# A change to a kernel

A Trainium2 kernel in raw Bass. Each change is traced through the code before it is run; then its result is given, and at the end why.

## The inputs

The reference program's inputs, by name, type and shape:

~~~text
L0_attn_x: float32 [2, 1024, 128]
L0_attn_w_qkv: float32 [128, 384]
L0_attn_w_out: float32 [128, 128]
L0_attn_head_scales: float32 [8]
L0_ffn_norm1_w: float32 [128]
L0_ffn_norm2_w: float32 [128]
L0_ffn_Wq: float32 [128, 128]
L0_ffn_Wdkv: float32 [64, 128]
L0_ffn_Wuk: float32 [128, 64]
L0_ffn_Wuv: float32 [128, 64]
L0_ffn_Wo: float32 [128, 128]
L0_ffn_ln_g: float32 [64]
L0_ffn_ln_b: float32 [64]
L0_ffn_gate_w: float32 [4, 128]
L0_ffn_gate_b: float32 [4]
L0_ffn_W1: float32 [4, 512, 128]
L0_ffn_b1: float32 [4, 512]
L0_ffn_W2: float32 [4, 128, 512]
L0_ffn_b2: float32 [4, 128]
~~~

## The kernel

This version passes the check below. Parts that the changes do not touch are left out, as marked.

~~~python
import struct
from contextlib import ExitStack
import numpy as np
import concourse.bass as bass
from concourse import mybir
F32 = mybir.dt.float32
BF16 = mybir.dt.bfloat16
I32 = mybir.dt.int32
ALU = mybir.AluOpType
ACT = mybir.ActivationFunctionType
AX_X = mybir.AxisListType.X
P = 128
B, T, C = 2, 1024, 128
NT = B * T // P
TB = T // P
NB = B * T // 512
HG = 4
VW = 32
E, HID = 4, 512
HC = HID // P
LAT = 64
SLOTS = 3
VSLOTS = 2
PSLOTS = 4
PARTS = 3
NEG = -1.0e30
TWO_ONES = struct.unpack("<f", b"\x80\x3f\x80\x3f")[0]
LN_EPS, RMS_EPS = 1e-5, 1e-6
class Attention:
    def __init__(self, n, hd, products, scale):
        self.n, self.hd, self.products, self.scale = n, hd, products, scale
        self.heads = C // hd
        self.gb = self.heads // HG
        self.groups = B * self.gb
        self.gw = HG * hd
        self.kprod = len(products) * hd
PRODUCTS = [(0, 0), (0, 1), (1, 0), (1, 1), (0, 2), (2, 0)]
ATT = [Attention(0, 16, PRODUCTS, 16 ** -0.5), Attention(1, 8, PRODUCTS, 8 ** -0.5)]
HALF = P // 2
MAXIMA = 3
HEADS = [0, 2, 1, 3]
GROUPS = [(at, g) for at in ATT for g in range(at.groups)]
NF = len(GROUPS)
HALVED = range(ATT[0].groups + 1)
def exp_steps():
    out = []
    for qb in range(T // 512):
        for j in [*range(4 * qb, 4 * qb + 4), *range(4 * qb)]:
            lo = max(0, (j - 4 * qb) * P)
            out.append((qb, j, lo, 512 - lo, j >= 4 * qb))
    return out
STEPS = exp_steps()
NS = len(STEPS)
END = [max(s for s in range(NS) if STEPS[s][0] == qb) for qb in range(T // 512)]
def exp_units():
    out = []
    for s, (_, _, _, n, _) in enumerate(STEPS):
        nh = min(2, 512 // n)
        out += [(s, h, nh) for h in HEADS if h % nh == 0]
    return out
UNITS = exp_units()
NU = len(UNITS)
LAST_UNIT = [max(v for v in range(NU) if UNITS[v][0] == s) for s in range(NS)]
MASKED = [s for s in range(NS) if STEPS[s][4]]
NM = len(MASKED)
def max_units():
    out = []
    for i in range(TB):
        for c in range(i // 4 + 1):
            w = min(512, (i + 1) * P - 512 * c)
            nh = min(2, 512 // w)
            out += [(i, c, (h + 2) % HG, nh, w) for h in HEADS if h % nh == 0]
    return out
MAXES = max_units()
NX = len(MAXES)
NX0 = sum(m[0] < 4 for m in MAXES)
assert NX % 2 == 0 and NS % PSLOTS == 0
PVB = 4
BANKS = [0, 1, 2, 3, 5, 6, 7]
MOST = {"scores": 3, "row maxima": 4, "side": 3}
def split_block(M):
    n, b = M // 8, M // 4 % 2
    return n, b, M % 2, M // 2 % 2
def block_of(n, b, k, i):
    return 8 * n + 4 * b + 2 * i + k
# ... lines 86 to 88 left out
    for F in range(NF):
        passed, done = 0, {}
        for v, (st, _, nh) in enumerate(UNITS):
# ... lines 92 to 102 left out
MAX_AHEAD, MAX_LENGTH = 1.2, 0.9
def maxima_steps():
    out = []
    for F in range(NF):
        first = F - (MAX_AHEAD if F else 1.0)
        for u in range(NX):
            out.append((first + MAX_LENGTH * u / NX, ("max", F, u)))
        for q in ((0, 1) if F == 0 else (2,)):
            pos = first + MAX_LENGTH * (NX0 / NX if (F, q) == (0, 0) else 1)
            out += [(pos, (kind, F, q)) for kind in ("combine", "turnmax", "rows")]
    return out
def before_first(b, i):
    out = [("feed", "x", b, i), ("feat", "x", b, i)]
    for m in (block_of(0, b, 0, i), block_of(0, b, 1, i)):
        out += [("proj", m, 0), ("hi", m), ("r1", m), ("mid", m), ("lo", m), ("store", m)]
    return out + [("v_proj", 0, b, i), ("v_out", 0, b, i)]
def root(of, b, blocks):
    return [("root", of, b, blocks, 0), ("power", of, b, blocks), ("root", of, b, blocks, 1)]
def between(b, i):
    q = block_of(1, b, 0, i)
    k = block_of(1, b, 1, i)
    return [("feed", "att0", b, i), ("feat", "att0", b, i), ("y", 0, b, i), ("residual", 0, b, i), ("moments", 0, b, i),
            *root("x1", b, (i,)), ("hat0", b, i), ("feed", "hat0", b, i), ("feat", "hat0", b, i),
            ("latent", b, i), ("lat_copy", b, i), ("proj", q, 0), ("rotate", q, 0), ("lat_moments", b, i),
            *root("latent", b, (i,)), ("lat_norm", b, i), ("proj", q, 1), ("rotate", q, 1), ("rotated", q),
            ("lat_turn", b, i), ("lat_feat", b, i), ("hi", q), ("r1", q), ("mid", q), ("lo", q), ("store", q),
            ("proj", k, 0), ("rotate", k, 0), ("proj", k, 1), ("rotate", k, 1), ("rotated", k),
            ("hi", k), ("r1", k), ("mid", k), ("lo", k), ("store", k), ("v_proj", 1, b, i), ("v_out", 1, b, i), ("x1", b, i)]
def ready(b, i):
    return [("feed", "att1", b, i), ("feat", "att1", b, i), ("y", 1, b, i), ("residual", 1, b, i),
            ("square", b, i), ("square_sum", b, i), *root("rms1", b, (i,)), ("hat", b, i), ("x12", b, i),
            ("feed", "hat1", b, i), ("feat", "hat1", b, i), ("gate", b, i), ("pick", b, i)]
def experts(b, i):
    out = []
    for c in range(E * HC + 2):
        if c < E * HC:
            out += [("hidden", b, i, c), ("relu", b, i, c)]
        if c % HC == 1 and c > HC:
            e = c // HC - 1
            out += [("expert", b, i, e, t) for t in range(4)] + [("pick_up", b, i, e)]
    return out
def results(b, i):
    return [("moments", 2, b, i), *root("result", b, (i,)), ("layer_norm", 2, b, i), ("out", b, i)]
READER = {"feed": "feat", "y": "residual", "latent": "lat_copy", "lat_turn": "lat_feat", "v_proj": "v_out",
          "gate": "pick", "hidden": "relu", "expert": "pick_up"}
def spread(steps, first, last):
    return [(first + (last - first) * k / len(steps), s) for k, s in enumerate(steps)]
def halves_of_load(F):
    return (0, 1) if F in HALVED else (2,)
def wanted():
    out = [(pos, "attention", s) for pos, s in attention() + maxima_steps()]
    def add(stream, steps):
        out.extend((pos, stream, s) for pos, s in steps)
    for b in range(B):
# ... lines 157 to 162 left out
    for F in range(NF):
# ... lines 164 to 170 left out
FIRST = [[(-2.0, -1.5), (-1.6, -1.1)], [(-0.5, 0.0), (-0.1, 0.4)]]
BETWEEN = [[(1.2, 1.21), (2.0, 2.01)], [(3.4, 4.9), (4.1, 5.6)]]
READY = [[(7.4, 7.9), (8.1, 8.4)], [(11.4, 11.6), (12.1, 12.2)]]
RESULTS = [[(13.5, 13.6), (13.6, 13.7)], [(14.0, 14.1), (14.1, 14.2)]]
EXPERTS = [[(7.9, 9.7), (9.7, 11.4)], [(11.6, 13.0), (13.0, 14.0)]]
OWN_LANE = {"evac": "out of banks", "turn": "out of banks", "combine": "row maxima", "turnmax": "row maxima",
# ... lines 177 to 180 left out
def lane(stream, step):
    kind = step[0]
    if kind in ("max", "load"):
        return step[:4] if kind == "load" else step[:2]
    if kind in ("hi", "r1", "mid", "lo", "store"):
        return "split", step[1]
    if kind in ("proj", "rotate", "rotated", "v_proj", "v_out"):
        return OWN_LANE[kind], step[1] >= (8 if OWN_LANE[kind] == "projections" else 1)
    return OWN_LANE.get(kind, stream)
PE, DVE, ACTE, POOL, SP = "pe", "dve", "act", "pool", "sp"
HOP = 0.07
AFTER_ISSUE = {PE: 0.17, DVE: 0.0, ACTE: 0.0, POOL: 0.0, SP: 2.2}
URGENT = 0.6
FEED, BACKLOG = 0.2, 2.0
SP_IDLE = 5.0
def halves_of_array(step):
    if step[0] == "scores":
        at, h = GROUPS[step[1]][0], UNITS[step[2]][1]
    else:
        at, h = GROUPS[step[1]][0], MAXES[step[2]][2]
    return (0, 1) if at.n == 0 else (h // 2,)
COSTS = {"feed": (PE, 0.58), "feat": (ACTE, 0.6), "proj": (PE, 0.87), "rotate": (DVE, 0.7), "rotated": (POOL, 1.27),
         "hi": (ACTE, 0.62), "mid": (ACTE, 0.63), "store": (SP, 0.42), "v_proj": (PE, 1.14), "v_out": (ACTE, 0.6),
         "combine": (DVE, 0.3), "rows": (SP, 1.0), "mask": (POOL, 0.64), "evac": (ACTE, 0.6), "y": (PE, 1.14),
         "residual": (DVE, 0.7), "moments": (DVE, 1.85), "root": (DVE, 0.63), "power": (ACTE, 0.55), "hat0": (ACTE, 1.2), "x1": (POOL, 1.7),
         "latent": (PE, 0.97), "lat_copy": (ACTE, 0.38), "lat_moments": (DVE, 1.55), "lat_norm": (ACTE, 1.1),
         "lat_turn": (PE, 0.58), "lat_feat": (ACTE, 0.6), "square": (ACTE, 0.62), "square_sum": (DVE, 0.7),
         "hat": (POOL, 1.3), "x12": (POOL, 1.3), "gate": (PE, 0.95), "pick": (DVE, 2.1), "hidden": (PE, 1.0),
         "relu": (ACTE, 0.6), "expert": (PE, 1.15), "pick_up": (DVE, 1.4), "layer_norm": (DVE, 1.4), "out": (SP, 0.5),
         "copy_v": (POOL, 0.66), "pads": (POOL, 3.6), "ones": (POOL, 4.0), "halves": (POOL, 1.7), "weights": (SP, 5.2), "moe_weights": (SP, 1.1),
         "partners": (POOL, 2.4), "quiet": (PE, 0.0)}
def costs(step):
    kind = step[0]
    if kind == "scores":
        st, _, nh = UNITS[step[2]]
        cols = nh * STEPS[st][3]
        return [(PE, cols / 2400 + 0.01 * nh), (ACTE, 0.17 + cols / 1180)]
    if kind == "max":
        i, c, _, nh, w = MAXES[step[2]]
        masked = (512 * c + w == (i + 1) * P) * nh * (128 if GROUPS[step[1]][0].n == 0 else 192)
        return [(PE, (masked + nh * w) / 2400 + 0.01 * nh), (DVE, 0.1 + nh * w / 880)]
    if kind == "pv":
        return [(PE, 0.16 + 0.00165 * STEPS[step[2]][3])]
    if kind == "turn":
        return [(PE, 0.6), (DVE, 0.65)]
    if kind == "turnmax":
        return [(PE, 0.12), (DVE, 1.25)]
    if kind == "load":
        queue = POOL if step[1:3] == (0, 1) else SP
        return [(queue, 0.55 * len(PRODUCTS) if queue == POOL else 0.34 * len(PRODUCTS) * (1 + GROUPS[step[1]][0].n))]
    if kind == "b2_parts":
        return [(DVE, 3.0), (SP, 1.2)]
    if kind == "r1":
        return [(DVE, 0.7) if step[1] < 8 else (POOL, 1.17)]
    if kind == "lo":
        return [(DVE, 0.7) if step[1] < 4 else (POOL, 1.17)]
    if kind == "root" and step[4] == 0:
        return [(DVE, 0.4 if step[1] == "x1" else 0.2)]
    if kind == "root" and step[1] in ("x1", "latent"):
        return [(DVE, 0.95)]
    if kind == "expert" and step[4] == 0:
        return [(PE, 1.45)]
    return [COSTS[kind]]
START = {PE: 5.0, DVE: 6.5, ACTE: 1.0, POOL: 6.4, SP: 4.5}
X_READY = [4.5, 6.3, 7.0, 8.0]
LANDS_LATER = {"weights": 4.0, "moe_weights": 10.0, "store": 1.0}
POOL_LANDS = 4.0
# ... lines 248 to 282 left out
        at, g = GROUPS[a[0]]
        return [("v_out", at.n, g // at.gb, i) for i in range(2)] + [("pv", a[0] - VSLOTS, NS - 1)] * (a[0] >= VSLOTS)
    if kind == "load":
        F, k, half = a
        at, g = GROUPS[F]
# ... lines 288 to 294 left out
        F, u = a
# ... lines 296 to 305 left out
        F, v = a
# ... lines 307 to 312 left out
        F, st = a
# ... lines 314 to 388 left out
def user_of_bank(step):
    kind = step[0]
    if kind == "scores":
        return "scores"
    if kind in ("max", "turn", "turnmax"):
        return "row maxima"
    if kind == "proj" or kind in READER and not (kind == "expert" and step[4]):
        return "side"
    return None
def reader_of_bank(step):
    if step[0] == "proj":
        return ("r1", step[1]) if step[1] < 8 else ("rotate", step[1], step[2])
    return (READER[step[0]],) + step[1:4] if step[0] in READER else step
def order(wanted):
    lanes = {}
    for pos, stream, step in sorted(wanted, key=lambda e: e[0]):
# ... lines 405 to 447 left out
        at = max(times)
# ... lines 449 to 453 left out
    def kinds_left(step):
        if step[0] == "combine":
            F, q = step[1:]
            return emitted_max.get(F, 0) < (NX0 if q == 0 else NX)
        return False
    def choose(banks):
        able = [b for b in banks if b not in bank_reader or bank_reader[b] in end]
        return min(able, key=lambda b: end[bank_reader[b]] if b in bank_reader else -1.0) if able else None
    banks = [*BANKS, PVB]
    while any(lanes.values()):
        best = []
        for name, waiting in lanes.items():
            if not waiting:
                continue
            picks = [0]
            if name[0] == "max" and last_tile is not None:
                F = name[1]
                left = min(len(waiting), 6)
                same_half = [k for k in range(left) if (waiting[k][1][2] < NX0) == (waiting[0][1][2] < NX0)]
                picks = [k for k in same_half if last_tile not in halves_of_array(waiting[k][1])][:1] or [0]
            for k in picks:
                at = ready(waiting[k][1], banks)
                if at is not None:
                    best.append((at[0], waiting[k][0], name, k, at[1]))
        _, pos, name, k, at = min(best, key=lambda x: max(x[0], 0.0) + URGENT * x[1])
        step = lanes[name].pop(k)[1]
        out.append(step)
        kind, time = step[0], at
# ... lines 482 to 495 left out
        for k, (engine, cost) in enumerate(costs(step)):
# ... lines 497 to 521 left out
SCHEDULE, ENDS, BANK_OF, FREED_BY = order(wanted())
MAX_ORDER = [[s[2] for s in SCHEDULE if s[:2] == ("max", F)] for F in range(NF)]
def plan():
    nth, turn_of, seen = {}, {}, {}
    for s in SCHEDULE:
        kind = s[0]
        seen[kind] = seen.get(kind, 0) + 1
        assert s not in nth
        nth[s] = seen[kind]
        if kind == "feed" and s[1][:3] == "att":
            assert ("turn", ATT[0].groups * int(s[1][3]) + ATT[int(s[1][3])].gb * (s[2] + 1) - 1, s[3]) in nth, s
        if kind in ("max", "turn", "turnmax"):
            turn_of[s] = len(turn_of) + 1
    return nth, turn_of
NTH, TURN_OF = plan()
STEP_KINDS = sorted({s[0] for s in SCHEDULE})
def nth(*step):
    return NTH[step]
def build(nc, a, out):
    ctx = ExitStack()
    with ctx:
        def sb(name, shape, dt=F32):
            return ctx.enter_context(nc.sbuf_tensor(name, shape, dt))
        def sem(name):
            return ctx.enter_context(nc.semaphore(name))
        ps = ctx.enter_context(nc.psum_tensor("ps", [P, 8, 512], F32))
        ident = sb("ident", [P, P])
        identb = sb("identb", [P, P], BF16)
        identx = sb("identx", [P, P], BF16)
        cmask = sb("cmask", [P, 2, P], BF16)
        cmaskx = sb("cmaskx", [P, 2, P], BF16)
        w_qkv = sb("w_qkv", [P, 3 * C])
        w_out = sb("w_out", [P, C])
        hs = sb("hs", [P, 8])
        sign = sb("sign", [P, 8, 3])
        geo = sb("geo", [P, 8, 3])
        geot = sb("geot", [P, 8])
        geou = sb("geou", [P, 8])
        wk = sb("wk", [P, C])
        norm_w = sb("norm_w", [P, 2])
        wq2 = sb("wq2", [P, 2, C])
        wdkv = sb("wdkv", [P, LAT])
        wuk = sb("wuk", [P, 2, C])
        wuv = sb("wuv", [P, C])
# ... lines 566 to 602 left out
        mparts = sb("mparts", [P, SLOTS, HG, TB, 2])
# ... lines 604 to 611 left out
        scr = [[nc.dram_tensor(f"scr{n}{k}", [3, B, C, T], BF16, kind="Internal").ap() for k in "qk"]
               for n in range(2)]
        done = {k: sem("done_" + k) for k in STEP_KINDS if k not in (
            "scores", "max", "store", "load", "rows", "out", "quiet", "weights", "moe_weights", "turn", "turnmax",
            "b2_parts", "combine")}
# ... lines 617 to 620 left out
        dchain, gchain = sem("dchain"), sem("gchain")
        wk_made, b2_split, b2_moved = sem("wk_made"), sem("b2_split"), sem("b2_moved")
        scored, exped = sem("scored"), sem("exped")
        given, taken = sem("given"), sem("taken")
# ... lines 625 to 632 left out
        def queries(F, more, h, lo, n):
            at = GROUPS[F][0]
            if at.n == 0:
                first = HG * 512 * (lo // 512) + h * 512 + lo % 512
                return qs[0:P - MAXIMA + more, F % SLOTS, first:first + n]
            base, first = HALF * (h // 2), h % 2 * T + lo
            return qs[base:base + HALF - MAXIMA + more, F % SLOTS, first:first + n]
        def keys(F, more, h, lo, n):
            at = GROUPS[F][0]
            if at.n == 0:
                return ks[0:P - MAXIMA + more, F % SLOTS, h, lo:lo + n]
            base = HALF * (h // 2)
            return ks[base:base + HALF - MAXIMA + more, F % SLOTS, h % 2, lo:lo + n]
        def loaded(F, i):
            return sum((16, 32, 64)[(G > 0) + (GROUPS[G][0].n == 1)] * len(PRODUCTS) for G in range(F % SLOTS, F + 1, SLOTS)
                       if i == 0 or G in HALVED)
        def rows_value(F):
            return 48 * (F + 1) + 48 * max(0, F + 1 - ATT[0].groups)
        def maxima_of(F, q):
            cols, place = (HG * TB, F % SLOTS) if q == 2 else (HG * TB // 2, (SLOTS, 0)[q])
            return cols, place, F + 1 + (q > 0)
        def stored_value(M):
            return 16 * (M // PARTS + 1)
        def scores_at(F, v):
            s, _, nh = UNITS[v]
            bank = ps[:, BANK_OF["scores", F, v], 0:nh * STEPS[s][3]]
            return bank.rearrange("p (h n) -> p h n", h=nh)
        def turn_bank(*step):
            return ps[:, BANK_OF[step], :]
        def maxes_at(F, u):
            _, _, _, nh, w = MAXES[u]
            return turn_bank("max", F, u)[:, 0:nh * w].rearrange("p (h w) -> p h w", h=nh)
        def by_group(at, b):
            return vall[:, b * T:(b + 1) * T].rearrange("p (g i w) -> p g i w", g=at.gb, i=TB)
        def root_rows(of, t):
            rows = {"x1": slice(0, 2), "result": slice(0, 1), "latent": slice(1, 2), "rms1": slice(1, 2)}[of]
            return (rstd[:, rows.start + k:rows.stop + k, t] for k in (0, 2, 4))
        def side(*step):
            return ps[:, BANK_OF[step], :]
        def tiles(t, b, i):
            return t[:, block_tiles(b, i), :]
        def block_tiles(b, i):
            return slice(TB * b + 4 * i, TB * b + 4 * i + 4)
        def columns(b, i):
            return slice(b * T + i * 512, b * T + i * 512 + 512)
        def load(queue, F, k, half):
            at, g = GROUPS[F]
            for i in ((half,), (half,), (0, 1))[half]:
                M = block_of(at.n, g // at.gb, k, i)
                queue.wait_ge(stored[M % PARTS], stored_value(M))
            if ("ones", F) in NTH:
                queue.wait_ge(done["ones"], 4 * nth("ones", F))
            elif F >= SLOTS:
                queue.wait_ge(scored, (F - SLOTS + 1) * NU)
            cols = (slice(0, T // 2), slice(T // 2, T), slice(0, T))[half]
            for j, pair in enumerate(at.products):
                src = scr[at.n][k][pair[k]].rearrange("b c t -> (b c) t")[g * at.gw:(g + 1) * at.gw, cols]
                if at.n == 1:
                    for pair_of in range(2):
# ... lines 692 to 694 left out
                        heads = src[pair_of * at.gw // 2:(pair_of + 1) * at.gw // 2, :]
                        queue.dma_start(to, heads.rearrange("(h d) t -> d h t", d=at.hd)).then_inc(qk_in[F % SLOTS][half % 2], 16)
                    continue
                part = slice(j * at.hd, (j + 1) * at.hd)
                if k == 1:
                    to = ks[part, F % SLOTS, :, cols]
                else:
                    to = qs[part, F % SLOTS, (slice(0, HG * 512), slice(HG * 512, HG * T), slice(0, HG * T))[half]]
                    to = to.rearrange("p (h t) -> p h t", h=HG)
                queue.dma_start(to, src.rearrange("(h d) t -> d h t", d=at.hd)).then_inc(
                    k_first[half] if (F, k) == (0, 1) else qk_in[F % SLOTS][half % 2], 16)
        @block.sync
        def _(sp):
            x_view = a["x"].rearrange("b (t p) c -> p (b t) c", p=P)
            for n in range(NB):
                sp.dma_start(x0[:, 4 * n:4 * n + 4, :], x_view[:, 4 * n:4 * n + 4, :]).then_inc(x_in[n], 16)
                if n == 0:
                    sp.dma_start(w_qkv[:, :], a["w_qkv"]).then_inc(wqkv_in, 16)
                    sp.dma_start(hs[:, :], a["hs"]).then_inc(geo_in, 16)
                    sp.dma_start(sign[:, :, :], a["sign"].rearrange("p (h j) -> p h j", j=3)).then_inc(geo_in, 16)
            def weights():
                for dst, src in [(w_out[:, :], "w_out"), (wq2[:, 0, :], "WqT"), (wdkv[:, :], "WdkvT"),
                                 (wuk[0:LAT, 0, :], "WukT"), (wuv[0:LAT, :], "WuvT"), (wo[:, :], "WoT"),
                                 (norm_w[:, 0:1], "norm1"), (norm_w[:, 1:2], "norm2"),
                                 (ln_gb[:, 0:1], "ln_g"), (ln_gb[:, 1:2], "ln_b"),
                                 (gate_w[:, :], "gateT"), (gate_b[:, :], "gate_b")]:
                    sp.dma_start(dst, a[src]).then_inc(w_in, 16)
                sp.dma_start(b2, a["b2"]).then_inc(b2_in, 16)
                sp.dma_start(cos[:, :], a["cos"]).then_inc(cs_in, 16)
                sp.dma_start(sin[:, :], a["sin"]).then_inc(cs_in, 16)
            def moe_weights():
                for dst, src in [(w1[:, :], "W1T"), (w2[:, :, :], "W2T"), (b1[:, :], "b1T")]:
                    sp.dma_start(dst, a[src]).then_inc(moe_in, 16)
            def move_b2():
                sp.wait_ge(b2_split, 3)
                for p in range(3):
                    sp.dma_start(b2p[p:p + 1, :], b2s[:, p, :]).then_inc(b2_moved, 16)
            def store(M):
                n, b, k, i = split_block(M)
                sp.wait_ge(done["lo"], nth("lo", M))
                dst = scr[n][k][:, b, :, i * 512:(i + 1) * 512]
                sp.dma_start(dst.rearrange("a c t -> c a t"), parts[:, M % PARTS, :, :]).then_inc(stored[M % PARTS], 16)
            def rows(F, q):
# ... lines 738 to 741 left out
                for p in range(3):
# ... lines 743 to 749 left out
                    if q == 2:
                        to = to.rearrange("a (c x) -> a c x", c=2)
                    sp.dma_start(to, src).then_inc(rows_in if q else rows_first, 16)
            o_view = out.rearrange("b (t p) c -> p (b t) c", p=P)
            for kind, *args in SCHEDULE:
# ... lines 755 to 772 left out
        def _(pool):
            pool.memset(ident[:, :], 0.0).then_inc(gchain, 1)
            pool.memset(identb[:, :], 0.0).then_inc(gchain, 1)
            pool.memset(cmask[:, :, :], 0.0).then_inc(gchain, 1)
            pool.wait_ge(gchain, 3)
            for t in (ident, identb):
                pool.affine_select(out=t[:, :], in_=t[:, :], compare_op=ALU.not_equal, fill=1.0,
                                   base=0, pattern=[[-1, P]], channel_multiplier=1).then_inc(made, 1)
            pool.affine_select(out=cmask[:, :, :], in_=cmask[:, :, :], compare_op=ALU.is_ge, fill=NEG,
                               base=0, pattern=[[0, 2], [-1, P]], channel_multiplier=1).then_inc(made, 1)
            pool.memset(mparts[:, :, :, 0:4, 1], -3.0e38).then_inc(made, 1)
            pool.memset(vs[:, :, :, :], 0.0).then_inc(made, 1)
            pool.wait_ge(made, 5)
# ... lines 786 to 792 left out
            pool.wait_ge(made, 10)
            before = [made, 10]
            def halves_of(slot, part, n):
                return (ks[part, slot, :, :].rearrange("p h t -> p (h t)")[:, 0:n].bitcast(F32),
                        qs[part, slot, 0:n].bitcast(F32))
            def pads(slot):
                pool.wait_ge(*before)
                keys32, queries32 = halves_of(slot, slice(96, P), HG * T)
                pool.memset(keys32, TWO_ONES).then_inc(done["pads"], 1)
                pool.memset(queries32, 0.0).then_inc(done["pads"], 1)
                pool.wait_ge(done["pads"], 2 * nth("pads", slot))
            def halves():
                pool.wait_ge(*before)
                pool.memset(identx[:, :], 0.0).then_inc(gchain, 1)
                pool.memset(cmaskx[:, :, :], 0.0).then_inc(gchain, 1)
                pool.wait_ge(gchain, 5)
                for first, base in ((0, HALF), (HALF, 0)):
                    part = slice(first, first + HALF)
                    pool.affine_select(out=identx[part, :], in_=identx[part, :], compare_op=ALU.not_equal, fill=1.0,
                                       base=base, pattern=[[-1, P]], channel_multiplier=1).then_inc(done["halves"], 1)
                    pool.affine_select(out=cmaskx[part, :, :], in_=cmaskx[part, :, :], compare_op=ALU.is_ge, fill=NEG,
                                       base=base, pattern=[[0, 2], [-1, P]], channel_multiplier=1).then_inc(done["halves"], 1)
                pool.wait_ge(done["halves"], 4)
            def partners():
                pool.wait_ge(w_in, 16 * 12)
                half = ATT[1].hd // 2
                for w in (wq2, wuk):
                    own = w[:, 0, :].rearrange("p (h d) -> p h d", d=2 * half)
                    pair = w[:, 1, :].rearrange("p (h d) -> p h d", d=2 * half)
                    pool.tensor_scalar(pair[:, :, 0:half], own[:, :, half:2 * half], -1.0, None, ALU.mult).then_inc(done["partners"], 1)
                    pool.tensor_copy(pair[:, :, half:2 * half], own[:, :, 0:half]).then_inc(done["partners"], 1)
            def ones(F):
                pool.wait_ge(scored, (F - SLOTS + 1) * NU)
                pool.wait_ge(*before)
                for first in (32, HALF + 32):
                    keys32, queries32 = halves_of(F % SLOTS, slice(first, first + 32), 2 * T)
                    pool.memset(keys32, TWO_ONES).then_inc(done["ones"], 1)
                    pool.memset(queries32, 0.0).then_inc(done["ones"], 1)
                pool.wait_ge(done["ones"], 4 * nth("ones", F))
            def copy_v(F):
                at, g = GROUPS[F]
                b = g // at.gb
                pool.wait_ge(done["v_out"], nth("v_out", at.n, b, 1))
                if F >= VSLOTS:
                    pool.wait_ge(done["pv"], nth("pv", F - VSLOTS, NS - 1))
                dst = vs[:, F % VSLOTS, :, :].rearrange("p t (h v) -> p t h v", v=VW)[:, :, :, 1:1 + at.hd]
                src = by_group(at, b)[:, g % at.gb, :, :].rearrange("p i (h d) -> p i h d", h=HG)
                pool.tensor_copy(dst, src).then_inc(done["copy_v"], 1)
            def mask(F, s):
                p = pr[:, s % PSLOTS, :, 0:P]
                pool.wait_ge(exped, nth("scores", F, LAST_UNIT[s]))
                pool.affine_select(out=p, in_=p, compare_op=ALU.is_ge, fill=0.0, base=0,
                                   pattern=[[0, HG], [1, P]], channel_multiplier=-1).then_inc(done["mask"], 1)
            for step in SCHEDULE:
                kind, *args = step
                if kind == "load" and args[:2] == [0, 1]:
                    load(pool, *args)
                    continue
                if kind == "pads":
                    pads(*args)
                elif kind == "halves":
                    halves()
                    before[:] = [done["halves"], 4]
                    continue
                elif kind == "partners":
                    partners()
                elif kind == "ones":
                    ones(*args)
                elif kind == "copy_v":
                    copy_v(*args)
                elif kind == "mask":
                    mask(*args)
                elif kind == "rotated":
                    M, = args
                    pool.wait_ge(done["rotate"], nth("rotate", M, 1))
                    if M > 8:
                        pool.wait_ge(done["r1"], nth("r1", M - 1))
                    pool.tensor_tensor(rope[:, 2, :], rope[:, 0, :], rope[:, 1, :], ALU.add).then_inc(done["rotated"], 1)
                elif kind == "r1" and args[0] >= 8:
                    M, = args
# ... lines 873 to 876 left out
                elif kind == "lo" and args[0] >= 4:
                    M, = args
# ... lines 879 to 898 left out
                elif kind == "x12":
                    b, i = args
                    pool.wait_ge(done["hat"], nth("hat", b, i))
                    pool.tensor_tensor(tiles(x0, b, i), tiles(x0, b, i), tiles(x1, b, i), ALU.add).then_inc(done["x12"], 1)
                else:
                    continue
                before[:] = [done[kind], {"ones": 4, "pads": 2, "partners": 4}.get(kind, 1) * nth(*step)]
        @block.tensor
        def _(pe):
            def wait_bank(*step):
                if step in FREED_BY:
                    reader = FREED_BY[step]
                    if reader[0] == "scores":
                        pe.wait_ge(exped, nth(*reader))
                    elif reader in TURN_OF:
                        pe.wait_ge(taken, TURN_OF[reader])
                    else:
                        pe.wait_ge(done[reader[0]], nth(*reader))
            def maxima(F, u):
                i, c, h0, nh, w = MAXES[u]
                bank = maxes_at(F, u)
                if F == 0 and u == MAX_ORDER[F][0]:
                    pe.wait_ge(made, 10)
                if u == MAX_ORDER[F][NX0] and F in HALVED:
                    pe.wait_ge(qk_in[F % SLOTS][1], loaded(F, 1))
                    if F == 0:
                        pe.wait_ge(k_first[1], 16 * len(ATT[0].products))
                if u == MAX_ORDER[F][0]:
                    if ("pads", F) in NTH:
                        pe.wait_ge(done["pads"], 2 * nth("pads", F))
                    pe.wait_ge(qk_in[F % SLOTS][0], loaded(F, 0))
                    if F == 0:
                        pe.wait_ge(k_first[0], 16 * len(ATT[0].products))
                    if F == ATT[0].groups:
                        pe.wait_ge(done["halves"], 4)
                wait_bank("max", F, u)
                diagonal = 512 * c + w == (i + 1) * P
                if diagonal and GROUPS[F][0].n == 0:
                    pe.matmul(bank[:, :, w - P:w], identb[:, :], cmask[:, 0:nh, :], start=True, stop=False,
                              skip_group_check=True)
                elif diagonal:
                    own = slice(HALF * (h0 // 2), HALF * (h0 // 2) + HALF)
                    low, high = ((identb, cmask), (identx, cmaskx))[::-1 if h0 // 2 else 1]
                    pe.matmul(bank[:, :, w - P:w], low[0][own, :], low[1][own, 0:nh, :], start=True, stop=False,
                              skip_group_check=True)
                    pe.matmul(bank[:, :, w - HALF:w], high[0][own, :], high[1][own, 0:nh, HALF:P], start=False, stop=False,
                              skip_group_check=True)
                for h in range(nh):
                    last = pe.matmul(bank[:, h, :], queries(F, 0, h0 + h, i * P, P),
                                     keys(F, 0, h0 + h, 512 * c, w),
                                     start=not diagonal, stop=True, skip_group_check=True)
                last.then_inc(given, 1)
            def scores(F, v):
                st, h0, nh = UNITS[v]
                qb, j, lo, n, _ = STEPS[st]
                wait_bank("scores", F, v)
# ... lines 955 to 967 left out
            def weigh(F, st):
                qb, j, lo, n, diagonal = STEPS[st]
                wait_bank("pv", F, st)
                if st == 0:
                    pe.wait_ge(done["copy_v"], nth("copy_v", F))
                if j == 4 * qb and (F or qb):
                    pe.wait_ge(done["evac"], nth("evac", F, qb) - 1)
# ... lines 975 to 982 left out
            def turn(F, q):
                pe.wait_ge(done["evac"], nth("evac", F, q))
                wait_bank("turn", F, q)
                bank = turn_bank("turn", F, q)
                for t in range(4):
                    last = pe.transpose(bank[:, t * P:(t + 1) * P], ot[:, q, t * P:(t + 1) * P], ident[:, :])
                last.then_inc(given, 1)
            def turn_max(F, q):
                n, place, nth_split = maxima_of(F, q)
                pe.wait_ge(combined, nth_split)
                wait_bank("turnmax", F, q)
                pe.transpose(turn_bank("turnmax", F, q)[0:n, 0:P], nmax[:, place, 0:n], ident[:, :]).then_inc(given, 1)
            def feed(src, b, i):
# ... lines 996 to 998 left out
                elif src[:3] == "att":
                    at = ATT[int(src[3])]
                    F = GROUPS.index((at, at.gb * (b + 1) - 1))
                    pe.wait_ge(taken, TURN_OF["turn", F, i])
                    tile = [att[:, 4 * i + t, b * C:(b + 1) * C] for t in range(4)]
                elif src == "hat0":
# ... lines 1005 to 1030 left out
            def by_tiles(step, src, weight, width=C):
                wait_bank(*step)
                for t in range(4):
                    last = pe.matmul(side(*step)[:, t * width:(t + 1) * width], src[:, t * P:(t + 1) * P], weight,
                                     start=True, stop=True)
                last.then_inc(done[step[0]], 1)
            def expert(b, i, e, t):
                to = side("expert", b, i, e, t)[:, t * P:(t + 1) * P]
                wait_bank("expert", b, i, e, t)
                pe.wait_ge(done["relu"], nth("relu", b, i, e * HC + HC - 1))
                if t == 0:
                    pe.matmul(side("expert", b, i, e, 0).rearrange("p (t c) -> p t c", c=C), ones3[0:3, :],
                              b2p[0:3, e * C:(e + 1) * C].unsqueeze(1).broadcast_to([PARTS, 4, C]),
                              start=True, stop=False, skip_group_check=True)
                for c in range(HC):
                    last = pe.matmul(to, hid[:, e % 2, c, t * P:(t + 1) * P], w2[:, e * HC + c, :],
                                     start=False, stop=(c == HC - 1), skip_group_check=True)
                last.then_inc(done["expert"], 1)
            pe.wait_ge(made, 3)
            pe.wait_ge(wqkv_in, 16)
            for step in SCHEDULE:
# ... lines 1052 to 1104 left out
                elif kind == "quiet":
                    pe.wait_ge(exped, NF * NU)
                    pe.wait_ge(done["evac"], NF * 2)
                    pe.wait_ge(taken, len(TURN_OF))
        @block.scalar
        def _(act):
            act.preload_act_table_set("natural_log_exp_and_others")
            for step in SCHEDULE:
                kind, *args = step
                if kind == "scores":
# ... lines 1115 to 1119 left out
                    act.activation(pr[:, st % PSLOTS, h0:h0 + nh, 0:STEPS[st][3]], scores_at(F, v), ACT.Exp,
                                   scale=GROUPS[F][0].scale).then_inc(exped, 1)
                elif kind == "evac":
                    F, q = args
                    act.wait_ge(done["pv"], nth("pv", F, END[q]))
                    act.copy(ot[:, q, :], ps[:, PVB, :]).then_inc(done["evac"], 1)
                elif kind == "feat":
# ... lines 1127 to 1129 left out
                    if src[:3] == "hat":
                        act.wait_ge(w_in, 16 * 12)
                        act.activation(dst, bank, ACT.Identity, scale=norm_w[:, int(src[3]):int(src[3]) + 1]).then_inc(done["feat"], 1)
                    else:
                        act.copy(dst, bank).then_inc(done["feat"], 1)
                elif kind == "hi":
                    M, = args
# ... lines 1137 to 1145 left out
                elif kind == "mid":
                    M, = args
                    act.wait_ge(done["r1"], nth("r1", M))
                    act.copy(parts[:, M % PARTS, 1, :], rest[:, M % 2, :]).then_inc(done["mid"], 1)
                elif kind == "v_out":
# ... lines 1151 to 1153 left out
                    if n == 1:
                        F = ATT[0].gb * (b + 1) - 1
                        act.wait_ge(done["copy_v"], nth("copy_v", F))
                    bank = side("v_proj", n, b, i)
                    act.copy(by_group(at, b)[:, :, 4 * i:4 * i + 4, :],
                             bank.rearrange("p (i g w) -> p g i w", i=4, g=at.gb)).then_inc(done["v_out"], 1)
                elif kind == "square":
                    b, i = args
# ... lines 1162 to 1206 left out
        def _(dve):
            linked = [0]
            def link(ins):
                linked[0] += 1
                ins.then_inc(dchain, 1)
                dve.wait_ge(dchain, linked[0])
            def combine(F, q):
                n, place, _ = maxima_of(F, q)
                tiles_of = (slice(0, TB // 2), slice(TB // 2, TB), slice(0, TB))[q]
                last_unit = MAX_ORDER[F][(NX0 if q == 0 else NX) - 1]
                dve.wait_ge(taken, TURN_OF["max", F, last_unit])
                to = nmax[:, place, 0:n]
                if q == 2 and GROUPS[F][0].n == 0:
                    for half in range(2):
                        ins = dve.tensor_reduce(to[:, 16 * half:16 * half + 16].rearrange("p (h i) -> p h i", h=HG),
                                                mparts[:, F % SLOTS, :, 4 * half:4 * half + 4, :], AX_X, ALU.max, negate=True)
                    ins.then_inc(combined, 1)
                else:
                    dve.tensor_reduce(to.rearrange("p (h i) -> p h i", h=HG), mparts[:, F % SLOTS, :, tiles_of, :],
                                      AX_X, ALU.max, negate=True).then_inc(combined, 1)
            def split_max(F, q):
                n, place, nth_split = maxima_of(F, q)
                index = TURN_OF["turnmax", F, q]
                src, np = turn_bank("turnmax", F, q)[0:n, 0:P], nparts[0:n, place, :, :]
                dve.wait_ge(given, index)
                dve.tensor_copy(np[:, 0, :], src).then_inc(ns_hi, 1)
                dve.wait_ge(ns_hi, nth_split)
                dve.tensor_tensor(nrow[0:n, 0, :], src, np[:, 0, :], ALU.subtract).then_inc(taken, 1)
                dve.wait_ge(taken, index)
                dve.tensor_copy(np[:, 1, :], nrow[0:n, 0, :]).then_inc(ns_mid, 1)
                dve.wait_ge(ns_mid, nth_split)
                dve.tensor_tensor(np[:, 2, :], nrow[0:n, 0, :], np[:, 1, :], ALU.subtract).then_inc(np_ready, 1)
            def normalise(F, q):
                at, g = GROUPS[F]
                src = turn_bank("turn", F, q).rearrange("p (t h v) -> p t h v", t=4, h=HG)
                dve.wait_ge(given, TURN_OF["turn", F, q])
                dve.reciprocal(rc[:, q, :, :], src[:, :, :, 0]).then_inc(rc_done, 1)
                dve.wait_ge(rc_done, 2 * F + q + 1)
                dst = att[:, 4 * q:4 * q + 4, g * at.gw:(g + 1) * at.gw].rearrange("p i (h d) -> p i h d", h=HG)
                w = rc[:, q, :, :].unsqueeze(3).broadcast_to([P, 4, HG, at.hd])
                dve.tensor_tensor(dst, src[:, :, :, 1:1 + at.hd], w, ALU.mult).then_inc(taken, 1)
            def moments(src, to, tiles):
                for t in tiles:
                    last = dve.bn_stats(stats[:, t, :], src(t))
                link(last)
                for t in tiles:
                    last = dve.bn_aggr(to[:, t, :], stats[:, t, :])
                return last
# ... lines 1255 to 1281 left out
            def b2_parts():
                dve.wait_ge(b2_in, 16)
                dve.wait_ge(stored[2], stored_value(5))
                dve.tensor_copy(b2s[:, 0, :], b2).then_inc(b2_split, 1)
                dve.wait_ge(b2_split, 1)
                link(dve.tensor_tensor(b2r, b2, b2s[:, 0, :], ALU.subtract))
                dve.tensor_copy(b2s[:, 1, :], b2r).then_inc(b2_split, 1)
                dve.wait_ge(b2_split, 2)
                dve.tensor_tensor(b2s[:, 2, :], b2r, b2s[:, 1, :], ALU.subtract).then_inc(b2_split, 1)
            def pick(b, i):
# ... lines 1292 to 1294 left out
                link(dve.tensor_tensor(logit[:, t, :], gates, gate_b[:, :].unsqueeze(1).broadcast_to([P, 4, E]), ALU.add))
                link(dve.tensor_reduce(lmax[:, t], logit[:, t, :], AX_X, ALU.max))
                link(dve.tensor_tensor(eq[:, t, :], logit[:, t, :], lmax[:, t].unsqueeze(2).broadcast_to([P, 4, E]), ALU.is_equal))
                link(dve.tensor_copy(onehot[:, t, 0], eq[:, t, 0]))
                for e in range(1, E):
                    before = eq[:, t, 0] if e == 1 else used[:, e % 2, t]
                    link(dve.tensor_tensor(onehot[:, t, e], eq[:, t, e], before, ALU.is_gt))
                    if e < E - 1:
                        link(dve.tensor_tensor(used[:, (e + 1) % 2, t], before, eq[:, t, e], ALU.max))
                dve.engine_nop().then_inc(done["pick"], 1)
            dve.wait_ge(wqkv_in, 16)
            dve.wait_ge(geo_in, 32)
            first3 = w_qkv[:, C:2 * C].rearrange("p (h d) -> p h d", h=8)[:, :, 0:3]
            link(dve.tensor_copy(wk[:, :], w_qkv[:, C:2 * C]))
            link(dve.tensor_tensor(geo[:, :, :], first3, sign[:, :, :], ALU.mult))
            link(dve.tensor_reduce(geot[:, :], geo[:, :, :], AX_X, ALU.add))
            link(dve.tensor_tensor(geou[:, :], geot[:, :], hs[:, :], ALU.mult))
            link(dve.tensor_scalar(geot[:, :], geou[:, :], 1.0 / (3.0 * ATT[0].scale), None, ALU.mult))
            link(dve.tensor_tensor(geo[:, :, :], sign[:, :, :], geot[:, :].unsqueeze(2).broadcast_to([P, 8, 3]), ALU.mult))
            wk3 = wk[:, :].rearrange("p (h d) -> p h d", h=8)[:, :, 0:3]
            dve.tensor_tensor(wk3, first3, geo[:, :, :], ALU.add).then_inc(wk_made, 1)
            for step in SCHEDULE:
                kind, *args = step
                if kind == "max":
                    F, u = args
                    i, c, h0, nh, _ = MAXES[u]
                    if F == 0 and u == MAX_ORDER[F][0]:
                        dve.wait_ge(made, 7)
                    dve.wait_ge(given, TURN_OF["max", F, u])
                    dve.tensor_reduce(mparts[:, F % SLOTS, h0:h0 + nh, i, c], maxes_at(F, u),
                                      AX_X, ALU.max).then_inc(taken, 1)
                elif kind == "combine":
                    combine(*args)
                elif kind == "turnmax":
                    split_max(*args)
                elif kind == "turn":
                    normalise(*args)
                elif kind == "b2_parts":
                    b2_parts()
                elif kind == "r1" and args[0] < 8:
                    M, = args
                    dve.wait_ge(done["hi"], nth("hi", M))
                    if M >= 2:
# ... lines 1338 to 1340 left out
                elif kind == "lo" and args[0] < 4:
                    M, = args
# ... lines 1343 to 1345 left out
                elif kind == "residual":
                    n, b, i = args
                    x, to = ((x0, xn), (x1, x0))[n]
                    dve.wait_ge(done["y"], nth("y", n, b, i))
                    if n == 1:
                        dve.wait_ge(done["x1"], nth("x1", b, i))
                    dve.tensor_tensor(tiles(to, b, i), tiles(x, b, i), side("y", n, b, i).rearrange("p (t c) -> p t c", c=C),
                                      ALU.add).then_inc(done["residual"], 1)
                elif kind == "moments":
                    which, b, i = args
# ... lines 1356 to 1368 left out
                elif kind == "square_sum":
# ... lines 1370 to 1372 left out
                    dve.tensor_reduce(rstd[:, 5, t0:t0 + 4], feat[:, columns(b, i)].rearrange("p (t c) -> p t c", c=C),
                                      AX_X, ALU.add).then_inc(done["square_sum"], 1)
                elif kind == "root":
                    inverse_root(*args)
# ... lines 1377 to 1408 left out
OUT = ((B, T, C), "float32")
def shape_constants():
    half = ATT[1].hd // 2
    inv = (np.float32(1.0) / np.power(np.float32(10000.0), np.arange(half, dtype=np.float32) / np.float32(half))).astype(np.float32)
    angle = (np.arange(T, dtype=np.float32)[None, :] * inv[:, None]).astype(np.float32)
    angle = np.tile(angle, (C // half, 1))
    signs = np.array([[(i >> 2 & 1) * 2 - 1, (i >> 1 & 1) * 2 - 1, (i & 1) * 2 - 1] for i in range(8)], np.float32)
    return {"cos": np.cos(angle), "sin": np.sin(angle), "sign": np.tile(signs.reshape(1, 24), (P, 1))}
def kernel(L0_attn_x, L0_attn_w_qkv, L0_attn_w_out, L0_attn_head_scales, L0_ffn_norm1_w, L0_ffn_norm2_w,
# ... lines 1418 to 1435 left out
    for name, value in given.items():
        v = np.ascontiguousarray(value)
        arrays[f"in_{name}"] = v
        aps[name] = nc.dram_tensor(f"in_{name}", v.shape, mybir.dt.from_np(v.dtype), kind="ExternalInput").ap()
    out = nc.dram_tensor("out_0", OUT[0], F32, kind="ExternalOutput").ap()
# ... lines 1441 to 1444 left out
~~~

## The check

Each version is built for the chip and then run in the instruction-level simulator with its race detector on. The run must end, and the outputs must be finite and agree with the reference within bounds. A version can fail by a data race, a semaphore race, a deadlock, NaN or inf, wrong values, a read of memory that it has not written, or a refusal by the build. The simulator fills memory that was never written with NaN and refuses most reads of bytes that still belong to an earlier tile.

## Change 1, to the kernel above

~~~diff
--- before.py
+++ after.py
@@ -42,6 +42,7 @@
 GROUPS = [(at, g) for at in ATT for g in range(at.groups)]
 NF = len(GROUPS)
 HALVED = range(ATT[0].groups + 1)
+MASKED_BY_DVE = range(9, NF)
 def exp_steps():
     out = []
     for qb in range(T // 512):
@@ -207,7 +208,7 @@
          "lat_turn": (PE, 0.58), "lat_feat": (ACTE, 0.6), "square": (ACTE, 0.62), "square_sum": (DVE, 0.7),
          "hat": (POOL, 1.3), "x12": (POOL, 1.3), "gate": (PE, 0.95), "pick": (DVE, 2.1), "hidden": (PE, 1.0),
          "relu": (ACTE, 0.6), "expert": (PE, 1.15), "pick_up": (DVE, 1.4), "layer_norm": (DVE, 1.4), "out": (SP, 0.5),
-         "copy_v": (POOL, 0.66), "pads": (POOL, 3.6), "ones": (POOL, 4.0), "halves": (POOL, 1.7), "weights": (SP, 5.2), "moe_weights": (SP, 1.1),
+         "copy_v": (POOL, 0.66), "pads": (POOL, 3.6), "ones": (POOL, 4.0), "halves": (POOL, 2.6), "weights": (SP, 5.2), "moe_weights": (SP, 1.1),
          "partners": (POOL, 2.4), "quiet": (PE, 0.0)}
 def costs(step):
     kind = step[0]
@@ -217,7 +218,10 @@
         return [(PE, cols / 2400 + 0.01 * nh), (ACTE, 0.17 + cols / 1180)]
     if kind == "max":
         i, c, _, nh, w = MAXES[step[2]]
-        masked = (512 * c + w == (i + 1) * P) * nh * (128 if GROUPS[step[1]][0].n == 0 else 192)
+        diagonal = 512 * c + w == (i + 1) * P
+        if step[1] in MASKED_BY_DVE:
+            return [(PE, nh * w / 2400 + 0.01 * nh), (DVE, (0.1 if not diagonal else 0.22 * nh) + nh * w / 880)]
+        masked = diagonal * nh * (128 if GROUPS[step[1]][0].n == 0 else 192)
         return [(PE, (masked + nh * w) / 2400 + 0.01 * nh), (DVE, 0.1 + nh * w / 880)]
     if kind == "pv":
         return [(PE, 0.16 + 0.00165 * STEPS[step[2]][3])]
@@ -550,6 +554,7 @@
         identx = sb("identx", [P, P], BF16)
         cmask = sb("cmask", [P, 2, P], BF16)
         cmaskx = sb("cmaskx", [P, 2, P], BF16)
+        cmaskv = sb("cmaskv", [P, 512], BF16)
         w_qkv = sb("w_qkv", [P, 3 * C])
         w_out = sb("w_out", [P, C])
         hs = sb("hs", [P, 8])
@@ -805,14 +810,18 @@
                 pool.wait_ge(*before)
                 pool.memset(identx[:, :], 0.0).then_inc(gchain, 1)
                 pool.memset(cmaskx[:, :, :], 0.0).then_inc(gchain, 1)
-                pool.wait_ge(gchain, 5)
+                pool.memset(cmaskv[:, :], 0.0).then_inc(gchain, 1)
+                pool.wait_ge(gchain, 6)
+                pool.affine_select(out=cmaskv[:, 512 - P:512], in_=cmaskv[:, 512 - P:512], compare_op=ALU.is_ge, fill=NEG,
+                                   base=0, pattern=[[-1, P]], channel_multiplier=1).then_inc(done["halves"], 1)
+                pool.wait_ge(done["halves"], 1)
                 for first, base in ((0, HALF), (HALF, 0)):
                     part = slice(first, first + HALF)
                     pool.affine_select(out=identx[part, :], in_=identx[part, :], compare_op=ALU.not_equal, fill=1.0,
                                        base=base, pattern=[[-1, P]], channel_multiplier=1).then_inc(done["halves"], 1)
                     pool.affine_select(out=cmaskx[part, :, :], in_=cmaskx[part, :, :], compare_op=ALU.is_ge, fill=NEG,
                                        base=base, pattern=[[0, 2], [-1, P]], channel_multiplier=1).then_inc(done["halves"], 1)
-                pool.wait_ge(done["halves"], 4)
+                pool.wait_ge(done["halves"], 5)
             def partners():
                 pool.wait_ge(w_in, 16 * 12)
                 half = ATT[1].hd // 2
@@ -852,7 +861,7 @@
                     pads(*args)
                 elif kind == "halves":
                     halves()
-                    before[:] = [done["halves"], 4]
+                    before[:] = [done["halves"], 5]
                     continue
                 elif kind == "partners":
                     partners()
@@ -930,9 +939,9 @@
                     if F == 0:
                         pe.wait_ge(k_first[0], 16 * len(ATT[0].products))
                     if F == ATT[0].groups:
-                        pe.wait_ge(done["halves"], 4)
+                        pe.wait_ge(done["halves"], 5)
                 wait_bank("max", F, u)
-                diagonal = 512 * c + w == (i + 1) * P
+                diagonal = 512 * c + w == (i + 1) * P and F not in MASKED_BY_DVE
                 if diagonal and GROUPS[F][0].n == 0:
                     pe.matmul(bank[:, :, w - P:w], identb[:, :], cmask[:, 0:nh, :], start=True, stop=False,
                               skip_group_check=True)
@@ -1317,12 +1326,20 @@
                 kind, *args = step
                 if kind == "max":
                     F, u = args
-                    i, c, h0, nh, _ = MAXES[u]
+                    i, c, h0, nh, w = MAXES[u]
                     if F == 0 and u == MAX_ORDER[F][0]:
                         dve.wait_ge(made, 7)
+                    if F == MASKED_BY_DVE[0] and u == MAX_ORDER[F][0]:
+                        dve.wait_ge(done["halves"], 5)
                     dve.wait_ge(given, TURN_OF["max", F, u])
-                    dve.tensor_reduce(mparts[:, F % SLOTS, h0:h0 + nh, i, c], maxes_at(F, u),
-                                      AX_X, ALU.max).then_inc(taken, 1)
+                    bank, to = maxes_at(F, u), mparts[:, F % SLOTS, h0:h0 + nh, i, c]
+                    if F in MASKED_BY_DVE and 512 * c + w == (i + 1) * P:
+                        for h in range(nh):
+                            last = dve.tensor_tensor_reduce(bank[:, h, :], bank[:, h, :], cmaskv[:, 512 - w:512], 1.0, -3.0e38,
+                                                            ALU.add, ALU.max, to[:, h:h + 1])
+                    else:
+                        last = dve.tensor_reduce(to, bank, AX_X, ALU.max)
+                    last.then_inc(taken, 1)
                 elif kind == "combine":
                     combine(*args)
                 elif kind == "turnmax":
~~~

### Trace

1. Hunks in order.
- `MASKED_BY_DVE = range(9, NF)` is a new constant.
- `COSTS["halves"]` goes from 1.7 to 2.6, and `costs` for "max" changes for F in that range. Both feed `order`, so SCHEDULE, BANK_OF and FREED_BY may move.
- `cmaskv` [P, 512] BF16 is a new SBUF tensor.
- `halves()` gains a memset (gchain up to 6) and an affine_select (done["halves"] up to 5). The waits on 4 become 5 in Pool, `before` and PE.
- PE `maxima` drops the mask matmuls for F in the range.
- DVE "max" waits for `done["halves"]` 5 once. It then masks and reduces diagonal tiles with `tensor_tensor_reduce`, in place in PSUM, with accumulators in `mparts`.

2. Which groups change? ATT[0] has C // 16 = 8 heads, gb = 2 and groups = 4. ATT[1] has 16 heads, gb = 4 and groups = 8. So NF = 12 and the range is 9, 10, 11, all with n == 1. The branch for n == 0 is never altered. HALVED is 0..4, so none of these groups is loaded in halves.

3. Pool counts. The three opening memsets bring gchain to 3. The old wait of 5 was 3 + 2, and with the third memset it is 3 + 3 = 6, which the new wait names. Each Q7 core serves its own partitions, and the affine_select touches the same partitions the memset wrote; the wait also orders them. The first select brings done["halves"] to 1, and the loop adds 2 × 2 = 4, making 5. Only Pool increments it. Printed waits on it are 1, 5, `before` 5, PE 5 and DVE 5, and no old 4 remains. Could a later absolute gchain wait in the Pool body now be met early? The printed Pool steps use `before` and `done`. Lines 879 to 898 are left out, so no claim is made about them.

4. Mask contents. `pattern=[[-1, P]]`, `channel_multiplier=1` and `base=0` keep 0 where p - j >= 0 and fill NEG where key j exceeds query p. The old path multiplied the identity by cmask, giving the same [query, key] triangle. The region written is columns 384:512, while 0:384 stay 0.0 from the memset. All 512 columns are therefore written on all 128 partitions.

5. Slices by hand.
- i = 0: c = 0, w = 128, nh = 2, mask columns 384:512, the triangle alone.
- i = 1: w = 256, nh = 2, columns 256:512, 128 zeros then the triangle.
- i = 2: w = 384, nh = 1, columns 128:512.
- i = 3: w = 512, nh = 1, columns 0:512.
- i = 4, c = 0: w = 512, and 512 != 640, so it is not diagonal and takes tensor_reduce.
- i = 4, c = 1: w = 128, 640 == 640, diagonal.
- i = 7, c = 1: w = 512, 1024 == 1024, full mask.

The diagonal block is always the last 128 columns of the tile, matching `w - P:w` of the removed matmul.

6. PE without the mask matmuls. `diagonal` is False for these F, so each head has `start=True`, `stop=True`. For nh = 2 the second start clears the bank's has_written bits. Does that lose head 0? The Trainium skill's page "PSUM — Partial Sum Buffer" says first_mm clears bits and not data, and nothing accumulates afterwards. Head 0 keeps its values. No wait sat in the removed block; `wait_bank` stays above it and `last.then_inc(given, 1)` below. The halves wait at F == 4 also remains, and identx is still needed for 4..8.

7. Operand legality on DVE. Output and in0 are fp32 PSUM, and in1 is bf16 SBUF. The PSUM page allows one tensor input from PSUM and requires 4-byte writes there; both hold. Both tensor operands have shape [P, w]. The accumulator is `to[:, h:h+1]`. `to` is [P, nh] with a step of TB × 2 elements, so the slice is [P, 1] fp32 in SBUF. Only one SBUF tensor is an input, so the two-quadrant hang cannot arise. Reading and writing in place uses the same address per element, and the PSUM input excludes the two-port mode. The positional order 1.0, -3.0e38, add, max, accumulator reads as scale, initial value, op0, op1. The builder's signature is not printed; with scale 1.0 the value does not depend on where the scale applies.

8. Values. A masked score becomes about -1e30, as in the fp32 accumulation before. Every query row has at least its own key unmasked in the diagonal tile, so the maximum is a real score. The seed -3.0e38 is finite and below everything. `mparts` for i < 4, c = 1 holds -3.0e38 from the early Pool memset; the new code writes c = 0 there, and both c for i >= 4. `combine` therefore reads written cells only.

9. Signalling with nh = 2. The first instruction carries no increment and `last` carries `taken`. Can `taken` come before head 0's accumulator lands? The PSUM page calls the VectorE queue strict FIFO, and the vector page says the next op starts after the pipe drains, though that alone is no visibility fence. `combine` waits for `taken` at the last max unit, whose increment belongs to this or a later instruction on the same engine. One increment per unit keeps TURN_OF counts exact. The accumulator of head 0 and the one of head 1 are different cells.

10. Does the new PSUM write conflict with another engine? PE's write precedes it through `given >= TURN_OF["max", F, u]`. The next owner of that bank waits through `wait_bank`: a reader in TURN_OF is waited on as `taken`, which follows the DVE write. The bank is owned by this unit alone in between, so ACT does not read it.

11. First read of cmaskv: `F == MASKED_BY_DVE[0] and u == MAX_ORDER[F][0]` waits for 5. MAX_ORDER comes from SCHEDULE, so it is the first F = 9 unit on DVE. Might an F = 10 unit precede it? Lanes are per F and positions for 10 begin 1 later than for 9. Even then, its given comes after PE has passed the F == 4 wait for 5, because PE issues in order. A deadlock is excluded too: Pool's halves depends on earlier Pool steps, and PE already needed it at F = 4.

12. Space and schedule. cmaskv adds 1024 bytes per partition; the total cannot be formed since lines 566 to 602 are left out. The cost edits reorder steps. BANK_OF, FREED_BY, NTH and TURN_OF are all derived from the new SCHEDULE, so printed waits follow it. `needs`, `order` and `ready` are partly left out and cannot be judged.

13. Weighing. No printed line yields a race, a stale count or a wrong mask. The riskiest new access is the in-place PSUM write by `tensor_tensor_reduce`, closed by `given` before and `last.then_inc(taken, 1)` after. Residual risk lies in the builder's acceptance of that instruction and in the reordered schedule. The forecast is that the version will pass.

Verdict before the run: it passes the check (chance of passing: 79 in 100).

### Result

The version passed the check. It also gave the right result on a Trainium2 chip.

## Why change 1 passed

A near version failed with a data race:

~~~text
RaceCondition: Serialization hazard (Pool instruction with Q7 core 4 reading SBUF partitions 64-79 then Pool instruction with Q7 core 0 reading SBUF partitions 64-79): the earlier instruction is Pool instruction #37 and engine Pool is only synchronized with Pool instructions through #36 when the current instruction issues; two Q7 cores both reading, or both writing, the same 16 SBUF partitions at the same time can corrupt data and hang the Pool engine (seen on trn2 hardware). Make the Pool engine wait for the earlier instruction's completion before it issues the current one.
Earlier instruction:
[cut]
~~~

From that version to this one:

~~~diff
--- before.py
+++ after.py
@@ -815,4 +815,5 @@
                 pool.affine_select(out=cmaskv[:, 512 - P:512], in_=cmaskv[:, 512 - P:512], compare_op=ALU.is_ge, fill=NEG,
                                    base=0, pattern=[[-1, P]], channel_multiplier=1).then_inc(done["halves"], 1)
+                pool.wait_ge(done["halves"], 1)
                 for first, base in ((0, HALF), (HALF, 0)):
                     part = slice(first, first + HALF)
~~~

The tightest place is inside `halves()`. The new `affine_select` on `cmaskv[:, 512 - P:512]` starts at partition 0 and spans all 128, so Q7 core 4 handles partitions 64-79. The loop's second trip, `first == HALF`, uses operands that start at partition 64. Cores are counted from the operand's start, so core 0 handles 64-79 there.

`pool.wait_ge(done["halves"], 1)` makes Pool wait for the first select's completion before the loop issues. The near version differs only by lacking that line. Its message reports core 4 then core 0 reading partitions 64-79, with Pool synchronised only through #36 while the earlier instruction is #37. The listing of the pair is cut off, but the added line waits only for the `cmaskv` select and `pool.wait_ge(gchain, 6)` covers only the memsets. So #37 is the `cmaskv` select, and the later instruction is a select of the second trip.

In the kernel before the change, `pool.wait_ge(gchain, 5)` finished the full-width memsets, and the two trips touched disjoint halves, 0-63 and 64-127. The deciding rule comes from the message: two Q7 cores both reading, or both writing, the same 16 partitions need a completion wait between them. The GPSIMD skill page adds that consecutive Pool instructions are not a barrier between cores.

The trace in hindsight. The pass was argued from steps 4 to 10: mask contents, slices, PSUM legality and signalling, which agree with the printed lines. The real risk stayed open. Step 3 only lists the wait: "Printed waits on it are 1, 5", and never asks what the wait on 1 holds apart. Its words "Each Q7 core serves its own partitions" are false for the loop's second trip: operands starting at partition 64 put core 0 on 64-79, which core 4 served in the `cmaskv` select. Step 13 names the PSUM write as riskiest, missing this. Step 7 guessed the positional arguments of `tensor_tensor_reduce`; step 12 left space and scheduling open, and step 3 the later gchain waits in left-out lines. The simulator pass and the right chip result settle those doubts for this version.

To carry over. When a Pool instruction over all 128 partitions is added before Pool instructions whose operands start at another partition, map the Q7 cores from each operand's start and check for a completion wait between them, even where the buffers differ.
